# A change to a kernel

A Trainium2 kernel in raw Bass. Each change is traced through the code before it is run; then its result is given, and at the end why.

## The inputs

From the reference program:

~~~python
kernel_name = 'mk_conv_seq_d2_conv_nchw512_0d2925'
_drawn_inputs = setup_inputs
def setup_inputs(seed: int = 0):
    np.random.seed(seed)
    _w = jnp.asarray
    def _rec_inputs():
        import jax
        import jax.numpy as jnp
        _gk = jax.random.key(seed)
        x = 7.22e-05 + 1 * jax.random.normal(jax.random.fold_in(_gk, 1), (4, 512, 64, 64), jnp.float32)
        return x
    x = _rec_inputs()
    def _L0_conv_setup():
        import jax, jax.numpy as jnp
        import numpy as np
        B, C, H, W = (4, 512, 64, 64)
        CI = C // 4
        key = jax.random.key(seed)
        ks = jax.random.split(key, 9)
        s = 1.0 / np.sqrt(C)
        si = 1.0 / np.sqrt(CI)
        return {'x': jax.random.normal(ks[0], (B, C, H, W), dtype=jnp.float32), 'wq': jax.random.uniform(ks[1], (CI, C), jnp.float32, -s, s), 'bq': jax.random.uniform(ks[2], (CI,), jnp.float32, -s, s), 'wk': jax.random.uniform(ks[3], (CI, C), jnp.float32, -s, s), 'bk': jax.random.uniform(ks[4], (CI,), jnp.float32, -s, s), 'wv': jax.random.uniform(ks[5], (CI, C), jnp.float32, -s, s), 'bv': jax.random.uniform(ks[6], (CI,), jnp.float32, -s, s), 'wo': jax.random.uniform(ks[7], (C, CI), jnp.float32, -si, si), 'bo': jax.random.uniform(ks[8], (C,), jnp.float32, -si, si)}
    _L0_conv_all = _L0_conv_setup()
    _L0_conv_in = {k: v for k, v in _L0_conv_all.items() if k in ('wq', 'bq', 'wk', 'bk', 'wv', 'bv', 'wo', 'bo', )}
    del _L0_conv_all
    def _L1_conv_setup():
        import jax, jax.numpy as jnp
        import numpy as np
        CB = 4
        CD = 128
        key = jax.random.key(seed)
        kx, kw = jax.random.split(key)
        x = jax.random.normal(kx, (8, 512, 128, 128), dtype=jnp.float32)
        wc = jax.random.normal(kw, (CB, CD, CD), dtype=jnp.float32) * 0.02
        return {'x': x, 'wc': wc}
    _L1_conv_all = _L1_conv_setup()
    _L1_conv_in = {k: v for k, v in _L1_conv_all.items() if k in ('wc', )}
    del _L1_conv_all
    return {
        "x": x,
        "L0_conv_wq": _L0_conv_in["wq"],
        "L0_conv_bq": _L0_conv_in["bq"],
        "L0_conv_wk": _L0_conv_in["wk"],
        "L0_conv_bk": _L0_conv_in["bk"],
        "L0_conv_wv": _L0_conv_in["wv"],
        "L0_conv_bv": _L0_conv_in["bv"],
        "L0_conv_wo": _L0_conv_in["wo"],
        "L0_conv_bo": _L0_conv_in["bo"],
        "L1_conv_wc": _L1_conv_in["wc"],
    }
def setup_inputs(seed=0):
    import zlib
    import numpy as np
    out = dict(_drawn_inputs(seed))
    spreads = {}
    factors = {'L0_conv_bq': 4.046, 'L0_conv_bk': 8.0, 'L0_conv_bv': 3.607}
    for name, (base, spread) in spreads.items():
        noise = np.random.default_rng([zlib.crc32(name.encode()), seed]).standard_normal(out[name].shape)
        drawn = base * np.exp(spread * noise) if base else spread * noise
        out[name] = jnp.asarray(drawn.astype(out[name].dtype))
    for name, factor in factors.items():
        out[name] = (out[name] * factor).astype(out[name].dtype)
    return out
~~~

## The kernel

This version passes the check below. Parts that the changes do not touch are left out, as marked.

~~~python
import concourse.bass as bass
from concourse import mybir
from contextlib import ExitStack
def attention_conv_kernel(nc: bass.Bass, x: bass.AP, wq: bass.AP, bq: bass.AP, wk: bass.AP,
                          bk: bass.AP, wv: bass.AP, bv: bass.AP, wo: bass.AP, bo: bass.AP,
                          wc: bass.AP, out: bass.AP):
    fp32 = mybir.dt.float32
    fp32r = mybir.dt.float32r
    ALU = mybir.AluOpType
    ACT = mybir.ActivationFunctionType
    AX = mybir.AxisListType
    B, C, H, W = x.shape
    N = H * W
    P = 128
    CT = C // P
    QC = 512
    CHUNKS = N // QC
    PAIRS = N // P // 2
    PT = QC // P
    RING = 4
    SPLIT_AT = PAIRS // 2 - 2
    assert wq.shape[0] == P and wc.shape[1] == P and PAIRS == 2 * CHUNKS and PAIRS >= 8
# ... lines 23 to 25 left out
    with ctx:
        def sb(name, shape, dt=fp32):
            return ctx.enter_context(nc.sbuf_tensor(name, shape, dt))
        def sem(name):
            return ctx.enter_context(nc.semaphore(name))
        wT_hi = sb("wT_hi", [P, 3, CT, P], fp32r)
        wT_lo = sb("wT_lo", [P, 3, CT, P], fp32r)
        M_sb = sb("M_sb", [P, CT, P])
        woM = sb("woM", [P, CT, P])
# ... lines 35 to 37 left out
        bo_c = sb("bo_c", [P, CT])
        y_bias = sb("y_bias", [P, CT])
        ident = sb("ident", [P, P])
        ones = sb("ones", [P, P])
        s_sb = sb("s_sb", [P, PAIRS, 2, QC])
        w_nat = s_sb[:, 0:2, :, :].rearrange("p a b n -> p (a b) n")
        wo_nat = s_sb[:, 2, 0, :].rearrange("p (g c) -> p g c", g=CT)
        x_raw = sb("x_raw", [P, CT, QC])
        xs_hi = sb("xs_hi", [P, CT, QC], fp32r)
        xs_lo = sb("xs_lo", [P, CT, QC], fp32r)
        k_hi = sb("k_hi", [P, N], fp32r)
        k_lo = sb("k_lo", [P, N], fp32r)
        v_nat = sb("v_nat", [P, PAIRS, P])
        v_hi = sb("v_hi", [P, PAIRS, P], fp32r)
        v_lo = sb("v_lo", [P, PAIRS, P], fp32r)
        q_hi = sb("q_hi", [P, QC], fp32r)
        q_lo = sb("q_lo", [P, QC], fp32r)
        p_nat = sb("p_nat", [P, RING, QC])
        p_hi = sb("p_hi", [P, RING, QC], fp32r)
        p_lo = sb("p_lo", [P, RING, QC], fp32r)
        max_sb = sb("max_sb", [P, QC])
        max_col = sb("max_col", [P, PT])
        max_all = sb("max_all", [P, QC])
        sum_sb = sb("sum_sb", [P, QC])
        sum2_sb = sb("sum2_sb", [P, QC])
        rsum_col = sb("rsum_col", [P, PT])
        rsum_all = sb("rsum_all", [P, QC])
        diag = sb("diag", [P, PT, P])
        a_sb = sb("a_sb", [P, QC])
        def bank(name, shape):
            return ctx.enter_context(nc.psum_tensor(name, shape, fp32))
        s_ps = bank("s_ps", [P, 2, 2, QC])
        pv_ps = bank("pv_ps", [P, QC])
        p_ps = bank("p_ps", [P, QC])
# ... lines 72 to 78 stand in the diff
        consts_ready = sem("consts_ready")
        ident_zero = sem("ident_zero")
        m_ready = sem("m_ready")
        setup_ps = sem("setup_ps")
        setup_hi = sem("setup_hi")
        setup_saved = sem("setup_saved")
        xkv_loaded = [sem(f"xkv_loaded{t}") for t in range(CHUNKS)]
        xq_loaded = sem("xq_loaded")
        xy_loaded = sem("xy_loaded")
        y_stored = sem("y_stored")
        xkv_hi = sem("xkv_hi")
        xkv_lo = sem("xkv_lo")
        xkv_used = sem("xkv_used")
        k_ready = sem("k_ready")
        k_hi_done = sem("k_hi_done")
        k_lo_done = sem("k_lo_done")
        v_hi_done = sem("v_hi_done")
        v_lo_done = sem("v_lo_done")
        v_nat_done = sem("v_nat_done")
        xq_hi = sem("xq_hi")
        xq_lo = sem("xq_lo")
        q_ready = sem("q_ready")
        q_hi_done = sem("q_hi_done")
        q_lo_done = sem("q_lo_done")
        s_ready = sem("s_ready")
        s_saved = sem("s_saved")
        max_done = sem("max_done")
        maxt_ready = sem("maxt_ready")
        maxcol_done = sem("maxcol_done")
        maxdiag_done = sem("maxdiag_done")
        maxb_ready = sem("maxb_ready")
        maxb_saved = sem("maxb_saved")
        sub_done = sem("sub_done")
        expn_done = sem("expn_done")
        exps_done = sem("exps_done")
        p_lo_done = sem("p_lo_done")
# ... lines 115 to 120 stand in the diff
        rsumb_ready = sem("rsumb_ready")
        rsum_saved = sem("rsum_saved")
        a_done = sem("a_done")
        y_ready = sem("y_ready")
        y_saved = sem("y_saved")
# ... lines 126 to 132 stand in the diff
            sp.sem_inc(y_stored, START)
            for n, w in enumerate((wq, wk, wv)):
                sp.dma_start(w_nat[:, n, :], w).then_inc(w_loaded, 16)
            sp.dma_start(wo_nat, wo.rearrange("(g p) c -> p g c", p=P)).then_inc(w_loaded, 16)
            sp.dma_start(M_sb[:, :, :], wc.rearrange("g j k -> j g k")).then_inc(w_loaded, 16)
            for column, bias in ((bq_c, bq), (bk_c, bk), (bv_c, bv)):
                sp.dma_start(column[:, :], bias.rearrange("(p a) -> p a", a=1)).then_inc(w_loaded, 16)
            for g in range(CT):
                sp.dma_start(bo_c[:, g:g + 1], bo[g * P:(g + 1) * P].rearrange("(p a) -> p a", a=1))\
                  .then_inc(w_loaded, 16)
            def x_chunk(b, t):
                return x_v[:, bass.ds(b, 1), :, bass.ds(t * QC, QC)].rearrange("p a c n -> p (a c) n")
            def load_kv(b, n):
                sp.dma_start(s_sb[:, 2 * n:2 * n + 2, :, :].rearrange("p a b n -> p (a b) n"),
                             x_chunk(b, n)).then_inc(xkv_loaded[n], 16)
            def load_q(b, t):
                sp.dma_start(x_raw[:, :, :], x_chunk(b, t)).then_inc(xq_loaded, 16)
            def load_y(b, t):
                sp.dma_start(x_raw[:, :, :], x_chunk(b, t)).then_inc(xy_loaded, 16)
            def store(b, t, g):
# ... lines 153 to 184 stand in the diff
            sp.wait_ge(y_stored, START + 16 * B * CHUNKS)
        @block.tensor
        def _(pe):
            pe.sem_inc(q_ready, START)
            pe.wait_ge(w_loaded, 16 * LOADS)
            pe.wait_ge(consts_ready, 2)
            for n in range(3):
                if n:
                    pe.wait_ge(setup_saved, n)
                for c in range(CT):
                    mm = pe.transpose(max_ps[:, c * P:(c + 1) * P], w_nat[:, n, c * P:(c + 1) * P],
                                      ident[:, :])
                mm.then_inc(setup_ps, 1)
            pe.wait_ge(m_ready, 1)
            for g in range(CT):
                pe.wait_ge(setup_saved, 3 + g)
                pe.matmul(max_ps[:, 0:P], wo_nat[:, g, :], M_sb[:, g, :], start=True, stop=True)\
                  .then_inc(setup_ps, 1)
            pe.wait_ge(setup_saved, 3 + CT)
            for g in range(CT):
                pe.matmul(max_ps[:, g:g + 1], woM[:, g, :], bv_c[:, :], start=True, stop=False)
                mm = pe.matmul(max_ps[:, g:g + 1], M_sb[:, g, :], bo_c[:, g:g + 1],
                               start=False, stop=True)
            mm.then_inc(setup_ps, 1)
            pe.wait_ge(setup_saved, SETUP_STEPS)
            def split_product(o, a_lo, a_hi, b_lo, b_hi, start, stop, **more):
                pe.matmul(o, a_lo, b_hi, start=start, stop=False, **more)
                pe.matmul(o, a_hi, b_lo, start=False, stop=False, **more)
                return pe.matmul(o, a_hi, b_hi, start=False, stop=stop, **more)
            def keys_values(t, n):
                u = t % 2
                if t >= 2:
                    pe.wait_ge(k_lo_done, n - 1)
                    pe.wait_ge(v_lo_done, n - 1)
                    pe.wait_ge(v_nat_done, n - 1)
                for c in range(CT):
                    pe.wait_ge(xkv_lo, CT * n + c + 1)
                    x_lo, x_hi = xs_lo[:, c, :], xs_hi[:, c, :]
                    mm = split_product(s_ps[:, u, 0, :], wT_lo[:, 1, c, :], wT_hi[:, 1, c, :], x_lo, x_hi,
                                       start=(c == 0), stop=(c == CT - 1))
                    if c == CT - 1:
                        mm.then_inc(k_ready, 1)
                    for k in range(PT):
                        block_k = slice(k * P, (k + 1) * P)
                        mm = split_product(s_ps[:, u, 1, block_k], x_lo[:, block_k], x_hi[:, block_k],
                                           wT_lo[:, 2, c, :], wT_hi[:, 2, c, :],
                                           start=(c == 0 and k == 0), stop=(c == CT - 1),
                                           skip_group_check=True)
                    mm.then_inc(xkv_used, 1)
            def queries(g):
                for c in range(CT):
                    pe.wait_ge(xq_lo, CT * g + c + 1)
                    mm = split_product(q_ps, wT_lo[:, 0, c, :], wT_hi[:, 0, c, :], xs_lo[:, c, :],
                                       xs_hi[:, c, :], start=(c == 0), stop=(c == CT - 1))
                mm.then_inc(q_ready, 1)
            def scores(p, g):
                if p >= 2:
                    pe.wait_ge(s_saved, PAIRS * g + p - 1)
                for h in range(2):
                    keys = slice((2 * p + h) * P, (2 * p + h + 1) * P)
                    mm = split_product(s_ps[:, p % 2, h, :], k_lo[:, keys], k_hi[:, keys],
                                       q_lo[:, :], q_hi[:, :], start=True, stop=True)
                mm.then_inc(s_ready, 1)
            def values(p, g):
                r = p % RING
                pe.wait_ge(expn_done, PAIRS * g + p + 1)
                pe.matmul(pv_ps[:, :], v_nat[:, p, :], p_nat[:, r, :], start=(p == 0), stop=False)
                pe.wait_ge(p_lo_done, PAIRS * g + p + 1)
                split_product(pv_ps[:, :], v_lo[:, p, :], v_hi[:, p, :], p_lo[:, r, :], p_hi[:, r, :],
                              start=False, stop=(p == LAST)).then_inc(pv_done, 1)
            def max_transpose(g):
                pe.wait_ge(max_done, 2 * PAIRS * (g + 1))
                for k in range(PT):
                    mm = pe.transpose(max_t[:, k, :], max_sb[:, k * P:(k + 1) * P], ident[:, :])
                mm.then_inc(maxt_ready, 1)
            def max_broadcast(g):
                pe.wait_ge(maxdiag_done, g + 1)
# ... lines 262 to 342 stand in the diff
        @block.scalar
        def _(act):
            act.sem_inc(y_saved, START)
            def split_x_kv(t, image, n):
                act.wait_ge(xkv_loaded[t], 16 * (image + 1))
                for c in range(CT):
                    if t:
                        act.wait_ge(xkv_used, CT * (n - 1) + c + 1)
                    act.activation(xs_hi[:, c, :], s_sb[:, 2 * t + c // 2, c % 2, :], ACT.Copy)\
                       .then_inc(xkv_hi, 1)
            def keys_values(t, n):
                u = t % 2
                act.wait_ge(k_ready, n + 1)
                act.activation(k_hi[:, t * QC:(t + 1) * QC], s_ps[:, u, 0, :], ACT.Identity,
                               bias=bk_c[:, :]).then_inc(k_hi_done, 1)
                v_blocks = s_ps[:, u, 1, :].rearrange("p (a h c) -> p a h c", h=2, c=P)
                act.wait_ge(xkv_used, CT * (n + 1))
                act.activation(v_hi[:, 2 * t:2 * t + 2, :], v_blocks[:, :, 1, :], ACT.Copy)\
                   .then_inc(v_hi_done, 1)
                act.activation(v_nat[:, 2 * t:2 * t + 2, :], v_blocks[:, :, 0, :], ACT.Copy)\
                   .then_inc(v_nat_done, 1)
            def split_x(c, g):
                act.wait_ge(xq_loaded, 16 * (g + 1))
                act.activation(xs_hi[:, c, :], x_raw[:, c, :], ACT.Copy).then_inc(xq_hi, 1)
            def queries(g):
                act.wait_ge(q_ready, START + g + 1)
                act.activation(q_hi[:, :], q_ps, ACT.Identity, bias=bq_c[:, :]).then_inc(q_hi_done, 1)
            def scores(p, g, over=None):
                act.wait_ge(s_ready, PAIRS * g + p + 1)
                if over is not None:
                    act.wait_ge(exps_done, PAIRS * over + p + 1)
                act.activation(s_sb[:, p, :, :], s_ps[:, p % 2, :, :], ACT.Copy).then_inc(s_saved, 1)
            def exp_whole(p, g):
                act.wait_ge(sub_done, PAIRS * g + p + 1)
                if p >= RING:
                    act.wait_ge(pv_done, PAIRS * g + p - RING + 1)
                    act.wait_ge(sum_done, PAIRS * g + p - RING + 1)
                act.activation(p_nat[:, p % RING, :], s_sb[:, p, 0, :], ACT.Exp).then_inc(expn_done, 1)
            def exp_split(p, g):
                act.activation(p_hi[:, p % RING, :], s_sb[:, p, 1, :], ACT.Exp)
                if p:
                    act.wait_ge(sum2_done, PAIRS * g + p)
                act.activation(p_ps[:, :], s_sb[:, p, 1, :], ACT.Exp).then_inc(exps_done, 1)
# ... lines 386 to 392 stand in the diff
                        scores(p - 1, g + 1, over=g)
                    exp_split(p, g)
                    if project and SPLIT_AT <= p < SPLIT_AT + CT:
                        split_x(p - SPLIT_AT, g + 2)
                    if renew is not None and p % 2 == 1:
                        t = p // 2
                        if t:
                            keys_values(t - 1, g + 1 + t - 1)
                        split_x_kv(t, renew, g + 1 + t)
                if ahead:
                    scores(LAST, g + 1, over=g)
                if project:
# ... lines 405 to 420 stand in the diff
                for p in range(PAIRS):
                    scores(p, g0)
# ... lines 423 to 439 stand in the diff
        @block.gpsimd
        def _(pool):
            pool.memset(ones[:, :], 1.0).then_inc(consts_ready, 1)
            pool.memset(ident[:, :], 0.0).then_inc(ident_zero, 1)
            pool.wait_ge(ident_zero, 1)
            pool.affine_select(out=ident[:, :], in_=ident[:, :], compare_op=ALU.not_equal, fill=1.0,
                               base=0, pattern=[[-1, P]], channel_multiplier=1).then_inc(consts_ready, 1)
            def split_x(c, g):
                pool.wait_ge(xq_hi, CT * g + c + 1)
                pool.tensor_tensor(xs_lo[:, c, :], x_raw[:, c, :], xs_hi[:, c, :].bitcast(fp32),
                                   ALU.subtract).then_inc(xq_lo, 1)
            def chunk(g, project):
                pool.wait_ge(maxb_saved, g + 1)
                for p in range(PAIRS):
                    pool.tensor_tensor(s_sb[:, p, :, :], s_sb[:, p, :, :],
                                       max_all[:, None, :].broadcast_to([P, 2, QC]), ALU.subtract)\
                        .then_inc(sub_done, 1)
                if project:
                    for c in range(CT):
                        split_x(c, g + 2)
            with pool.Fori(0, B) as b:
                g0 = b * CHUNKS
                for g in (g0, g0 + 1):
                    for c in range(CT):
                        split_x(c, g)
                with pool.Fori(0, CHUNKS - 2) as t:
                    chunk(g0 + t, True)
                chunk(g0 + CHUNKS - 2, False)
                chunk(g0 + CHUNKS - 1, False)
        @block.vector
        def _(dve):
            dve.sem_inc(a_done, START)
            dve.wait_ge(consts_ready, 2)
            dve.wait_ge(w_loaded, 16 * LOADS)
            for g in range(CT):
                add = dve.tensor_tensor(M_sb[:, g, :], M_sb[:, g, :], ident[:, :], ALU.add)
            add.then_inc(m_ready, 1)
            for n in range(3):
                dve.wait_ge(setup_ps, n + 1)
                hi = wT_hi[:, n, :, :].rearrange("p c o -> p (c o)")
                dve.tensor_copy(hi, max_ps[:, :]).then_inc(setup_hi, 1)
                dve.wait_ge(setup_hi, n + 1)
                dve.tensor_tensor(wT_lo[:, n, :, :].rearrange("p c o -> p (c o)"), max_ps[:, :],
                                  hi.bitcast(fp32), ALU.subtract).then_inc(setup_saved, 1)
            for g in range(CT):
                dve.wait_ge(setup_ps, 4 + g)
                dve.tensor_copy(woM[:, g, :], max_ps[:, 0:P]).then_inc(setup_saved, 1)
            dve.wait_ge(setup_ps, 4 + CT)
            dve.tensor_copy(y_bias[:, :], max_ps[:, 0:CT]).then_inc(setup_saved, 1)
            def split_x_kv(t, n):
                for c in range(CT):
                    dve.wait_ge(xkv_hi, CT * n + c + 1)
                    dve.tensor_tensor(xs_lo[:, c, :], s_sb[:, 2 * t + c // 2, c % 2, :],
                                      xs_hi[:, c, :].bitcast(fp32), ALU.subtract).then_inc(xkv_lo, 1)
            def keys_values(t, n):
                u = t % 2
                dve.wait_ge(k_hi_done, n + 1)
                cols = slice(t * QC, (t + 1) * QC)
                dve.scalar_tensor_tensor(out=k_lo[:, cols], in0=s_ps[:, u, 0, :], scalar=bk_c[:, :],
                                         in1=k_hi[:, cols].bitcast(fp32), op0=ALU.add,
                                         op1=ALU.subtract).then_inc(k_lo_done, 1)
                dve.wait_ge(v_hi_done, n + 1)
                dve.wait_ge(v_nat_done, n + 1)
                v_blocks = s_ps[:, u, 1, :].rearrange("p (a h c) -> p a h c", h=2, c=P)
                dve.tensor_tensor(v_lo[:, 2 * t:2 * t + 2, :], v_blocks[:, :, 1, :],
                                  v_hi[:, 2 * t:2 * t + 2, :].bitcast(fp32), ALU.subtract)\
                   .then_inc(v_lo_done, 1)
            def queries(g):
                dve.wait_ge(q_hi_done, g + 1)
# ... lines 509 to 515 stand in the diff
                if p == 0 and h == 0:
                    dve.tensor_copy(max_ps[:, :], tile).then_inc(max_done, 1)
                    return
                dve.wait_ge(max_done, 2 * (PAIRS * g + p) + h)
                to = max_sb if (p == LAST and h == 1) else max_ps
                dve.tensor_tensor(to[:, :], tile, max_ps[:, :], ALU.max).then_inc(max_done, 1)
            def sum_whole(p, g):
                dve.wait_ge(expn_done, PAIRS * g + p + 1)
                tile = p_nat[:, p % RING, :]
                if p == 0:
# ... lines 526 to 533 stand in the diff
                    dve.wait_ge(pv_done, PAIRS * g + p - RING + 1)
                dve.tensor_tensor(p_lo[:, p % RING, :], p_ps[:, :], p_hi[:, p % RING, :].bitcast(fp32),
                                  ALU.subtract).then_inc(p_lo_done, 1)
            def sum_split(p, g):
                if p == 0:
                    dve.tensor_copy(sum2_sb[:, :], p_ps[:, :]).then_inc(sum2_done, 1)
                    return
# ... lines 541 to 546 stand in the diff
                   .then_inc(done, 1)
            def max_columns(g):
                dve.wait_ge(maxt_ready, g + 1)
                dve.tensor_reduce(max_col[:, :], max_t, AX.X, ALU.max).then_inc(maxcol_done, 1)
                dve.wait_ge(maxcol_done, g + 1)
                to_diagonal(max_col, maxdiag_done)
            def rsum_columns(g, ahead):
                dve.wait_ge(sumc_ready, g + 1)
                dve.reciprocal(rsum_col[:, :], sum_ps[:, 0:PT]).then_inc(rsumcol_done, 1)
                dve.wait_ge(rsumcol_done, g + 1)
# ... lines 557 to 608 stand in the diff
_INS = ["x", "L0_conv_wq", "L0_conv_bq", "L0_conv_wk", "L0_conv_bk", "L0_conv_wv", "L0_conv_bv",
        "L0_conv_wo", "L0_conv_bo", "L1_conv_wc"]
def kernel(**inputs):
    import numpy as _np
    import concourse.bacc as _bacc
    from concourse import mybir as _mybir
    from concourse.bass_utils import run_bass_kernel_spmd as _run
    nc = _bacc.Bacc("TRN2", target_bir_lowering=False, num_devices=1)
    arrays, args = {}, []
    for name in _INS:
        a = _np.ascontiguousarray(inputs[name])
        arrays[f"in_{name}_dram"] = a
        args.append(nc.dram_tensor(f"in_{name}_dram", a.shape, _mybir.dt.from_np(a.dtype),
                                   kind="ExternalInput").ap())
    shape = tuple(inputs["x"].shape)
    out = nc.dram_tensor("out_dram", shape, _mybir.dt.float32, kind="ExternalOutput").ap()
    attention_conv_kernel(nc, *args, out)
    r = _run(nc, [arrays], core_ids=[0])
    return r.results[0]["out_dram"]
~~~

## The check

Each version is built for the chip and then run in the instruction-level simulator with its race detector on. The run must end, and the outputs must be finite and agree with the reference within bounds. A version can fail by a data race, a semaphore race, a deadlock, NaN or inf, wrong values, a read of memory that it has not written, or a refusal by the build. The simulator fills memory that was never written with NaN and refuses most reads of bytes that still belong to an earlier tile.

## Change 1, to the kernel above

~~~diff
--- before.py
+++ after.py
@@ -72,7 +72,7 @@
         sum_ps = bank("sum_ps", [P, QC])
         max_ps = bank("max_ps", [P, QC])
         q_ps = s_ps[:, 0, 0, :]
-        y_ps = [s_ps[:, 0, 1, :], s_ps[:, 1, 0, :], s_ps[:, 1, 1, :], s_ps[:, 0, 0, :]]
+        y_ps = [s_ps[:, 0, 1, :], s_ps[:, 0, 0, :], s_ps[:, 1, 0, :], s_ps[:, 1, 1, :]]
         max_t = max_ps[:, :].rearrange("p (k j) -> p k j", k=PT)
         diag_row = diag[:, :, :].rearrange("p k j -> p (k j)")
         w_loaded = sem("w_loaded")
@@ -115,6 +115,7 @@
         pv_done = sem("pv_done")
         sum_done = sem("sum_done")
         sum2_done = sem("sum2_done")
+        total_done = sem("total_done")
         sumc_ready = sem("sumc_ready")
         rsumcol_done = sem("rsumcol_done")
         rsumdiag_done = sem("rsumdiag_done")
@@ -126,7 +127,8 @@
         SETUP_STEPS = 3 + CT + 1
         LOADS = 5 + 3 + CT
         LAST = PAIRS - 1
-        START = 1
+        MAX_LAG = 5
+        START = CT
         block = ctx.enter_context(nc.Block())
         @block.sync
         def _(sp):
@@ -153,32 +155,43 @@
                 sp.wait_ge(y_saved, START + CT * (g + 1))
                 sp.dma_start(out_v[:, bass.ds(b, 1), :, bass.ds(t * QC, QC)]
                              .rearrange("p a c n -> p (a c) n"), x_raw[:, :, :]).then_inc(y_stored, 16)
-            def image(b, last):
-                g0 = b * CHUNKS
-                sp.wait_ge(y_stored, START + 16 * g0)
+            def first_queries(b, g0):
                 load_q(b, 0)
                 sp.wait_ge(xq_lo, CT * (g0 + 1))
                 load_q(b, 1)
-                with sp.Fori(0, CHUNKS - 2) as t:
+            def image(b, last):
+                g0 = b * CHUNKS
+                sp.wait_ge(xq_lo, CT * (g0 + 2))
+                sp.wait_ge(y_stored, START + 16 * g0)
+                load_q(b, 2)
+                with sp.Fori(1, CHUNKS - 2) as t:
                     g = g0 + t
+                    sp.wait_ge(y_stored, START + 16 * (g - 1))
                     sp.wait_ge(xq_lo, CT * (g + 2))
-                    sp.wait_ge(y_stored, START + 16 * g)
                     load_q(b, t + 2)
                     sp.wait_ge(xq_lo, CT * (g + 3))
-                    load_y(b, t)
-                    store(b, t, g)
+                    load_y(b, t - 1)
+                    store(b, t - 1, g - 1)
                 for t in range(CHUNKS - 2, CHUNKS):
                     g = g0 + t
-                    sp.wait_ge(y_stored, START + 16 * g)
-                    load_y(b, t)
+                    sp.wait_ge(y_stored, START + 16 * (g - 1))
+                    load_y(b, t - 1)
                     if t == CHUNKS - 1 and not last:
                         for n in range(CHUNKS):
                             sp.wait_ge(exps_done, PAIRS * g + 2 * n + 2)
                             load_kv(b + 1, n)
-                    store(b, t, g)
+                    store(b, t - 1, g - 1)
+                g = g0 + CHUNKS - 1
+                sp.wait_ge(y_stored, START + 16 * g)
+                if not last:
+                    first_queries(b + 1, g0 + CHUNKS)
+                    sp.wait_ge(xq_lo, CT * (g0 + CHUNKS + 2))
+                load_y(b, CHUNKS - 1)
+                store(b, CHUNKS - 1, g)
             sp.wait_ge(setup_saved, SETUP_STEPS)
             for n in range(CHUNKS):
                 load_kv(0, n)
+            first_queries(0, 0)
             with sp.Fori(0, B - 1) as b:
                 image(b, False)
             image(B - 1, True)
@@ -262,81 +275,88 @@
                 pe.matmul(max_ps[:, :], ones[:, :], diag_row, start=True, stop=True)\
                   .then_inc(maxb_ready, 1)
             def sum_columns(g):
-                pe.wait_ge(sum_done, PAIRS * (g + 1))
-                pe.wait_ge(sum2_done, PAIRS * (g + 1))
+                pe.wait_ge(total_done, g + 1)
                 for k in range(PT):
-                    queries_k = slice(k * P, (k + 1) * P)
-                    pe.matmul(sum_ps[:, k:k + 1], sum_sb[:, queries_k], ones[:, 0:1],
-                              start=True, stop=False)
-                    mm = pe.matmul(sum_ps[:, k:k + 1], sum2_sb[:, queries_k], ones[:, 0:1],
-                                   start=False, stop=True)
+                    mm = pe.matmul(sum_ps[:, k:k + 1], sum_sb[:, k * P:(k + 1) * P], ones[:, 0:1],
+                                   start=True, stop=True)
                 mm.then_inc(sumc_ready, 1)
             def rsum_broadcast(g):
                 pe.wait_ge(rsumdiag_done, g + 1)
                 pe.matmul(sum_ps[:, :], ones[:, :], diag_row, start=True, stop=True)\
                   .then_inc(rsumb_ready, 1)
-            def chunk(g, ahead, project, renew):
+            def second_layer(c, g):
+                if g is not None:
+                    if c == 0:
+                        pe.wait_ge(xy_loaded, 16 * (g + 1))
+                        pe.wait_ge(a_done, START + g + 1)
+                    pe.matmul(y_ps[c], M_sb[:, c, :], x_raw[:, c, :], start=True, stop=False)
+                    pe.matmul(y_ps[c], woM[:, c, :], a_sb[:, :], start=False, stop=True)\
+                      .then_inc(y_ready, 1)
+            def between(y, maximum, total):
+                second_layer(0, y)
+                if maximum is not None:
+                    max_transpose(maximum)
+                    pe.wait_ge(q_lo_done, maximum + 1)
+                if total is not None:
+                    sum_columns(total)
+                second_layer(1, y)
+                if maximum is not None:
+                    pe.wait_ge(s_saved, PAIRS * (maximum + 1))
+                    max_broadcast(maximum)
+                second_layer(2, y)
+                if total is not None:
+                    rsum_broadcast(total)
+                second_layer(3, y)
+            def chunk(g, ahead, project, renew, y):
                 if ahead:
                     pe.wait_ge(q_lo_done, g + 2)
-                    pe.wait_ge(y_saved, START + CT * g)
-                elif renew:
-                    pe.wait_ge(y_saved, START + CT * g)
                 pe.wait_ge(a_done, START + g)
                 for p in range(PAIRS):
                     if ahead:
+                        if p < 2:
+                            pe.wait_ge(y_saved, START + CT * (g - 1 if y else g) - 2 * (1 - p))
                         scores(p, g + 1)
                     if p:
                         values(p - 1, g)
                         if renew and p % 2 == 0:
                             keys_values(p // 2 - 1, g + 1 + p // 2 - 1)
+                if ahead or project:
+                    pe.wait_ge(s_saved, PAIRS * (g + 2) - 1)
                 if project:
-                    pe.wait_ge(s_saved, PAIRS * (g + 2) - 1)
                     queries(g + 2)
                 values(LAST, g)
-                if ahead:
-                    max_transpose(g + 1)
-                sum_columns(g)
                 if renew:
                     keys_values(CHUNKS - 1, g + CHUNKS)
                     pe.wait_ge(k_lo_done, g + 1 + CHUNKS)
                     pe.wait_ge(v_lo_done, g + 1 + CHUNKS)
                     pe.wait_ge(v_nat_done, g + 1 + CHUNKS)
-                if ahead:
-                    pe.wait_ge(s_saved, PAIRS * (g + 2))
-                pe.wait_ge(xy_loaded, 16 * (g + 1))
-                pe.matmul(y_ps[0], M_sb[:, 0, :], x_raw[:, 0, :], start=True, stop=False)
-                if ahead:
-                    max_broadcast(g + 1)
-                pe.matmul(y_ps[1], M_sb[:, 1, :], x_raw[:, 1, :], start=True, stop=False)
-                rsum_broadcast(g)
-                if project:
-                    pe.wait_ge(q_lo_done, g + 3)
-                for c in range(2, CT):
-                    pe.matmul(y_ps[c], M_sb[:, c, :], x_raw[:, c, :], start=True, stop=False)
-                pe.wait_ge(a_done, START + g + 1)
-                for c in range(CT):
-                    pe.matmul(y_ps[c], woM[:, c, :], a_sb[:, :], start=False, stop=True)\
-                      .then_inc(y_ready, 1)
-            def image(b, last):
-                g0 = b * CHUNKS
-                pe.wait_ge(k_lo_done, g0 + CHUNKS)
-                pe.wait_ge(y_saved, START + CT * g0)
+                between(g - 1 if y else None, g + 1 if ahead else None, g)
+            def first_scores(g0, y):
                 queries(g0)
                 pe.wait_ge(q_lo_done, g0 + 1)
-                pe.wait_ge(v_lo_done, g0 + CHUNKS)
-                pe.wait_ge(v_nat_done, g0 + CHUNKS)
                 for p in range(PAIRS):
                     scores(p, g0)
                 pe.wait_ge(s_saved, PAIRS * (g0 + 1) - 1)
                 queries(g0 + 1)
-                max_transpose(g0)
-                max_broadcast(g0)
-                with pe.Fori(0, CHUNKS - 2) as t:
-                    chunk(g0 + t, True, True, False)
-                chunk(g0 + CHUNKS - 2, True, False, False)
-                chunk(g0 + CHUNKS - 1, False, False, not last)
+                between(y, g0, None)
+            def image(b, last):
+                g0 = b * CHUNKS
+                chunk(g0, True, True, False, False)
+                with pe.Fori(1, CHUNKS - 2) as t:
+                    chunk(g0 + t, True, True, False, True)
+                chunk(g0 + CHUNKS - 2, True, False, False, True)
+                chunk(g0 + CHUNKS - 1, False, False, not last, True)
+                pe.wait_ge(y_saved, START + CT * (g0 + CHUNKS - 1))
+                if not last:
+                    first_scores(g0 + CHUNKS, g0 + CHUNKS - 1)
+                else:
+                    between(g0 + CHUNKS - 1, None, None)
             for t in range(CHUNKS):
                 keys_values(t, t)
+            pe.wait_ge(k_lo_done, CHUNKS)
+            pe.wait_ge(v_lo_done, CHUNKS)
+            pe.wait_ge(v_nat_done, CHUNKS)
+            first_scores(0, None)
             with pe.Fori(0, B - 1) as b:
                 image(b, False)
             image(B - 1, True)
@@ -386,7 +406,22 @@
             def max_broadcast(g):
                 act.wait_ge(maxb_ready, g + 1)
                 act.activation(max_all[:, :], max_ps[:, :], ACT.Copy).then_inc(maxb_saved, 1)
-            def chunk(g, ahead, project, renew):
+            def second_layer(c, g):
+                if g is not None:
+                    act.wait_ge(y_ready, CT * g + c + 1)
+                    act.activation(x_raw[:, c, :], y_ps[c], ACT.Gelu, bias=y_bias[:, c:c + 1])\
+                       .then_inc(y_saved, 1)
+            def between(y, maximum, total):
+                second_layer(0, y)
+                second_layer(1, y)
+                if maximum is not None:
+                    max_broadcast(maximum)
+                second_layer(2, y)
+                if total is not None:
+                    act.wait_ge(rsumb_ready, total + 1)
+                    act.activation(rsum_all[:, :], sum_ps[:, :], ACT.Copy).then_inc(rsum_saved, 1)
+                second_layer(3, y)
+            def chunk(g, ahead, project, renew, y):
                 for p in range(PAIRS):
                     exp_whole(p, g)
                     if ahead and p:
@@ -405,16 +440,8 @@
                     queries(g + 2)
                 if renew is not None:
                     keys_values(CHUNKS - 1, g + CHUNKS)
-                if ahead:
-                    max_broadcast(g + 1)
-                act.wait_ge(rsumb_ready, g + 1)
-                act.activation(rsum_all[:, :], sum_ps[:, :], ACT.Copy).then_inc(rsum_saved, 1)
-                for c in range(CT):
-                    act.wait_ge(y_ready, CT * g + c + 1)
-                    act.activation(x_raw[:, c, :], y_ps[c], ACT.Gelu, bias=y_bias[:, c:c + 1])\
-                       .then_inc(y_saved, 1)
-            def image(b, last):
-                g0 = b * CHUNKS
+                between(g - 1 if y else None, g + 1 if ahead else None, g)
+            def first_scores(g0, y):
                 for c in range(CT):
                     split_x(c, g0)
                 queries(g0)
@@ -423,17 +450,25 @@
                     if p < CT:
                         split_x(p, g0 + 1)
                 queries(g0 + 1)
-                max_broadcast(g0)
-                with act.Fori(0, CHUNKS - 2) as t:
-                    chunk(g0 + t, True, True, None)
-                chunk(g0 + CHUNKS - 2, True, False, None)
-                chunk(g0 + CHUNKS - 1, False, False, None if last else b + 1)
+                between(y, g0, None)
+            def image(b, last):
+                g0 = b * CHUNKS
+                chunk(g0, True, True, None, False)
+                with act.Fori(1, CHUNKS - 2) as t:
+                    chunk(g0 + t, True, True, None, True)
+                chunk(g0 + CHUNKS - 2, True, False, None, True)
+                chunk(g0 + CHUNKS - 1, False, False, None if last else b + 1, True)
+                if not last:
+                    first_scores(g0 + CHUNKS, g0 + CHUNKS - 1)
+                else:
+                    between(g0 + CHUNKS - 1, None, None)
             act.wait_ge(setup_saved, SETUP_STEPS)
             for t in range(CHUNKS):
                 split_x_kv(t, 0, t)
                 if t:
                     keys_values(t - 1, t - 1)
             keys_values(CHUNKS - 1, CHUNKS - 1)
+            first_scores(0, None)
             with act.Fori(0, B - 1) as b:
                 image(b, False)
             image(B - 1, True)
@@ -509,7 +544,8 @@
                 dve.scalar_tensor_tensor(out=q_lo[:, :], in0=q_ps, scalar=bq_c[:, :],
                                          in1=q_hi[:, :].bitcast(fp32), op0=ALU.add,
                                          op1=ALU.subtract).then_inc(q_lo_done, 1)
-            def running_max(p, h, g):
+            def running_max(i, g):
+                p, h = divmod(i, 2)
                 if h == 0:
                     dve.wait_ge(s_saved, PAIRS * g + p + 1)
                 tile = s_sb[:, p, h, :]
@@ -526,8 +562,7 @@
                     dve.tensor_copy(sum_ps[:, :], tile).then_inc(sum_done, 1)
                     return
                 dve.wait_ge(sum_done, PAIRS * g + p)
-                to = sum_sb if p == LAST else sum_ps
-                dve.tensor_tensor(to[:, :], tile, sum_ps[:, :], ALU.add).then_inc(sum_done, 1)
+                dve.tensor_tensor(sum_ps[:, :], tile, sum_ps[:, :], ALU.add).then_inc(sum_done, 1)
             def rest_of_split(p, g):
                 dve.wait_ge(exps_done, PAIRS * g + p + 1)
                 if p >= RING:
@@ -541,6 +576,11 @@
                 dve.wait_ge(sum2_done, PAIRS * g + p)
                 dve.tensor_tensor(sum2_sb[:, :], p_ps[:, :], sum2_sb[:, :], ALU.add)\
                    .then_inc(sum2_done, 1)
+            def total(g):
+                dve.wait_ge(sum_done, PAIRS * (g + 1))
+                dve.wait_ge(sum2_done, PAIRS * (g + 1))
+                dve.tensor_tensor(sum_sb[:, :], sum_ps[:, :], sum2_sb[:, :], ALU.add)\
+                   .then_inc(total_done, 1)
             def to_diagonal(column, done):
                 dve.tensor_tensor(diag[:, :, :], ident[:, None, :].broadcast_to([P, PT, P]),
                                   column[:, :, None].broadcast_to([P, PT, P]), ALU.mult)\
@@ -557,52 +597,62 @@
                 if ahead:
                     dve.wait_ge(maxb_ready, g + 2)
                 to_diagonal(rsum_col, rsumdiag_done)
-            def normalise(g):
+            def normalise(g, y):
                 dve.wait_ge(rsum_saved, g + 1)
-                dve.wait_ge(pv_done, PAIRS * (g + 1))
+                if y:
+                    dve.wait_ge(y_ready, CT * g)
                 dve.tensor_tensor(a_sb[:, :], pv_ps[:, :], rsum_all[:, :], ALU.mult).then_inc(a_done, 1)
-            def chunk(g, ahead, project, renew):
+            def chunk(g, ahead, project, renew, y):
+                steps = 0
                 for p in range(PAIRS):
+                    until = min(2 * p, p * (2 * PAIRS - MAX_LAG) // LAST) if ahead else 0
                     sum_whole(p, g)
-                    if ahead and p:
-                        running_max(p - 1, 0, g + 1)
+                    if steps < until:
+                        running_max(steps, g + 1)
+                        steps += 1
                     rest_of_split(p, g)
-                    if ahead and p:
-                        running_max(p - 1, 1, g + 1)
+                    if steps < until:
+                        running_max(steps, g + 1)
+                        steps += 1
                     sum_split(p, g)
                     if renew and p % 2 == 1:
                         t = p // 2
                         if t:
                             keys_values(t - 1, g + 1 + t - 1)
                         split_x_kv(t, g + 1 + t)
+                if renew:
+                    keys_values(CHUNKS - 1, g + CHUNKS)
                 if ahead:
-                    running_max(LAST, 0, g + 1)
-                    running_max(LAST, 1, g + 1)
+                    for i in range(steps, 2 * PAIRS):
+                        running_max(i, g + 1)
+                total(g)
                 if project:
                     queries(g + 2)
                 if ahead:
                     max_columns(g + 1)
-                if renew:
-                    keys_values(CHUNKS - 1, g + CHUNKS)
                 rsum_columns(g, ahead)
-                normalise(g)
+                normalise(g, y)
+            def first_scores(g0):
+                queries(g0)
+                for i in range(2 * PAIRS):
+                    running_max(i, g0)
+                queries(g0 + 1)
+                max_columns(g0)
             def image(b, last):
                 g0 = b * CHUNKS
-                queries(g0)
-                for p in range(PAIRS):
-                    for h in range(2):
-                        running_max(p, h, g0)
-                queries(g0 + 1)
-                max_columns(g0)
-                with dve.Fori(0, CHUNKS - 2) as t:
-                    chunk(g0 + t, True, True, False)
-                chunk(g0 + CHUNKS - 2, True, False, False)
-                chunk(g0 + CHUNKS - 1, False, False, not last)
+                chunk(g0, True, True, False, False)
+                with dve.Fori(1, CHUNKS - 2) as t:
+                    chunk(g0 + t, True, True, False, True)
+                chunk(g0 + CHUNKS - 2, True, False, False, True)
+                chunk(g0 + CHUNKS - 1, False, False, not last, True)
+                if not last:
+                    first_scores(g0 + CHUNKS)
             for t in range(CHUNKS):
                 split_x_kv(t, t)
                 if t:
                     keys_values(t - 1, t - 1)
             keys_values(CHUNKS - 1, CHUNKS - 1)
+            first_scores(0)
             with dve.Fori(0, B - 1) as b:
                 image(b, False)
             image(B - 1, True)
~~~

### Trace

1. Hunks in order.
 - `y_ps` is reordered: `y_ps[1]` becomes `s_ps[:, 0, 0, :]`, the region also named `q_ps`.
 - `total_done` is added; `START` goes from 1 to `CT`; `MAX_LAG = 5` is new.
 - sync: `first_queries` is split out, and `load_y` and `store` lag one chunk. This touches `x_raw`, `xq_lo`, `y_stored`, `xy_loaded`.
 - tensor: `sum_columns` reads only `sum_sb`; `second_layer`, `between` and `first_scores` are new; y waits move; the second layer of chunk g-1 runs at the end of chunk g.
 - scalar: the same `between`, with Gelu writing `x_raw` and `max_all`/`rsum_all` copies interleaved.
 - vector: `running_max` takes a step index; `total` is added; `normalise` drops the `pv_done` wait and gains a `y_ready` wait; `queries` and `max_columns` follow `total`.

2. Numbers: C = 512, N = 4096, so CT = 4, CHUNKS = 8, PAIRS = 16, LAST = 15, SPLIT_AT = 6, START = 4. `s_ps` holds 2·2·512 fp32 per partition, four banks. `y_ps[0]` is (0,1), `y_ps[1]` is (0,0), `y_ps[2]` is (1,0), `y_ps[3]` is (1,1).

3. Does `x_raw` survive the new sync order? In image 0, `load_q(0)`, wait `xq_lo` 4, `load_q(1)`, wait 8, `load_q(2)`. At t=1: `y_stored` START+0, `xq_lo` 12, `load_q(3)`, `xq_lo` 16, `load_y(0)`, and the store waits `y_saved` START+4. At t=5: `y_stored` START+64, `load_q(7)`, `xq_lo` 32, `load_y(4)`. At t=6 and 7, `load_y(5)` and `load_y(6)` follow stores 4 and 5. At the end, `y_stored` START+112, then `first_queries(1, 8)`, `xq_lo` 40, `load_y(7)`. Each load follows the last reader or store of the buffer; closed by those waits.

4. Do the early `scores` overwrite y banks? In chunk g with y, p=0 waits `START + CT*(g-1) - 2`: for g=2 that is 6, two Gelus of chunk 0's layer, exactly `y_ps[0]` and `y_ps[1]`, the two banks of `s_ps[:, 0]`. p=1 waits 8, all four. Chunk 0 has y false and waits 2 then 4 at g=0, which the initial START meets. The reordering of `y_ps` fits this, and these waits close it.

5. Chunk 7 has lost the `elif renew` wait on `y_saved`. `keys_values(0, 8)` first writes `s_ps[:, 0]` at p=2, after `xkv_lo`, which follows `xkv_hi`, issued by ScalarE after its four Gelus of chunk 6's `between`. The Trainium skill says the ScalarE queue is strict FIFO, so the increment comes after those reads. The chain closes it.

6. `normalise` without `pv_done`: `rsum_saved` follows `rsumb_ready`, a matmul issued after `values(LAST, g)`. The skill states that matmuls complete in program order, so `pv_ps` is final. `a_sb` is rewritten only after `y_ready` CT·g, hence after layer g-1 has read it.

7. `total` reads `sum_ps` (PSUM) and `sum2_sb` (SBUF), one PSUM input, legal on VectorE, and writes `sum_sb`. `sum_columns` waits `total_done` g+1 before it reads `sum_sb` and overwrites `sum_ps`. The running maximum: `until` at p=15 is min(30, 27) = 27, and at any p is at most 2p, so step i uses pair i//2 below p, whose `s_saved` the step awaits; the remainder runs in the tail. Closed by the per-pair wait and the `max_done` chain.

8. `y_ps[1]` is `q_ps`. Who last wrote and reads that bank when `second_layer(1, y)` starts? In chunk g with project, TensorE runs `queries(g + 2)` into `q_ps`, then `values(LAST, g)`, then `between(g - 1, g + 1, g)`. The readers are ScalarE `act.activation(q_hi[:, :], q_ps, ...)` and VectorE `scalar_tensor_tensor(out=q_lo..., in0=q_ps...)`, which increments `q_lo_done`.

9. Which value of `q_lo_done` marks those reads? VectorE `queries(g)` waits `q_hi_done` g+1 and increments `q_lo_done` to g+1. The chunk's opening `pe.wait_ge(q_lo_done, g + 2)` therefore covers query index g+1. Index g+2 needs g+3, the value of the removed line `pe.wait_ge(q_lo_done, g + 3)`. `between` has `pe.wait_ge(q_lo_done, maximum + 1)` with maximum = g+1, which is g+2. In chunk 1 it waits 3, already met at the chunk's start, while the reads of query 3 end at 4.

10. Does another wait supply the order? Chunk 1 on TensorE between `queries(3)` and `second_layer(1, 0)`:
 - `values(15, 1)`: `expn_done` and `p_lo_done`, increments that ScalarE and VectorE make ahead of their `queries(3)`.
 - `second_layer(0, 0)`: `xy_loaded` 16 and `a_done` START+1. `load_y(0)` waits only `xq_lo` 16, GpSimd's split of x, which feeds `queries(3)` and precedes it.
 - `max_transpose(2)`: `max_done` 96, issued by VectorE before its `queries(3)`.
 - `sum_columns(1)`: `total_done` 2; in VectorE's chunk `total(g)` stands before `queries(g + 2)`.
 None follows the `q_ps` reads. `max_broadcast(2)` does, through `maxdiag_done` after `max_columns`, yet it stands after `second_layer(1, y)`.

11. So in chunk 1 the matmul `pe.matmul(y_ps[c], M_sb[:, c, :], x_raw[:, c, :], start=True, ...)` with c=1 writes the bank that VectorE may still read for `q_lo[3]`, and that ScalarE may still read for `q_hi[3]`. Chunk 0 and the first `first_scores` have y None, so chunk 1 is the first trip with the conflict; it repeats for t = 2 to 5. At an image change the same `between(7, 8, None)` waits 9 while `queries(9)` needs 10. Chunk 6 does not project, and its wait of 8 suffices there.

12. Could a hang come first? The wait on g+2 is always met. `y_ready` CT·g in `normalise` needs `second_layer(3)`, which follows `rsum_broadcast`, fed by `rsum_columns` ahead of `normalise`. `rsum_columns` needs `maxb_ready`, which TensorE issues before `rsum_broadcast`. `xy_loaded` for layer 7 needs `xq_lo` 40, which the `first_scores` splits on ScalarE and GpSimd supply before their `between`. No cycle.

13. Apart from `w_loaded`, which is awaited only at its total `16 * LOADS`, semaphore values rise in order, one producer per count after START's initial increment. Nothing printed adds a second meeting increment.

14. Ranking: the unordered write of `y_ps[1]` over `q_ps` in chunk 1 stands in the program on every schedule, since no wait links it to the reads. Wrong q values are only a possible consequence. The forecast is a data race on PSUM, with a bank conflict possible in the same place.

Verdict before the run: it fails with a data race (chance of passing: 4 in 100).

### Result

The version failed with a data race.

~~~text
PsumBankConflict: PSUM bank conflict (core 0): PE WRITE(s_ps) and the earlier Activation READ(s_ps) both use PSUM bank 0, partitions 0-31, and nothing orders them: the earlier instruction is Activation instruction #223 and engine PE is only synchronized with Activation instructions through #222.
Prior Instruction I-4665 : ACT Activation wait:S[q_ready]>=R[Activation_tmp_4662] out=[dt.float32r@q_hi_set:[[512, 128], [1, 512]]] in=[dt.float32@s_ps_set:[[2048, 128], [1, 512]], dt.float32@bq_c_set:[[1, 128], [1, 1]], 1, 0] func=ActivationFunctionType.Identity  update:S[q_hi_done]++1
Current Instruction I-1760 :  PE Matmult out=[dt.float32@s_ps_set:[[2048, 128], [1, 512]]] in=[dt.float32@x_raw_set+512:[[2048, 128], [1, 512]], dt.float32@M_sb_set+128:[[512, 128], [1, 128]]] start_tensor_calc=True stop_tensor_calc=False tile_size=(128, 128) tile_position=(0, 0) 
~~~

## Why change 1 failed

Another version passed the same check. Against the failing version:

~~~diff
--- before.py
+++ after.py
@@ -292,11 +292,12 @@
                     pe.matmul(y_ps[c], M_sb[:, c, :], x_raw[:, c, :], start=True, stop=False)
                     pe.matmul(y_ps[c], woM[:, c, :], a_sb[:, :], start=False, stop=True)\
                       .then_inc(y_ready, 1)
-            def between(y, maximum, total):
+            def between(y, maximum, total, projected):
                 second_layer(0, y)
                 if maximum is not None:
                     max_transpose(maximum)
-                    pe.wait_ge(q_lo_done, maximum + 1)
+                    if projected:
+                        pe.wait_ge(q_lo_done, maximum + 2)
                 if total is not None:
                     sum_columns(total)
                 second_layer(1, y)
@@ -330,7 +331,7 @@
                     pe.wait_ge(k_lo_done, g + 1 + CHUNKS)
                     pe.wait_ge(v_lo_done, g + 1 + CHUNKS)
                     pe.wait_ge(v_nat_done, g + 1 + CHUNKS)
-                between(g - 1 if y else None, g + 1 if ahead else None, g)
+                between(g - 1 if y else None, g + 1 if ahead else None, g, project)
             def first_scores(g0, y):
                 queries(g0)
                 pe.wait_ge(q_lo_done, g0 + 1)
@@ -338,7 +339,7 @@
                     scores(p, g0)
                 pe.wait_ge(s_saved, PAIRS * (g0 + 1) - 1)
                 queries(g0 + 1)
-                between(y, g0, None)
+                between(y, g0, None, True)
             def image(b, last):
                 g0 = b * CHUNKS
                 chunk(g0, True, True, False, False)
@@ -350,7 +351,7 @@
                 if not last:
                     first_scores(g0 + CHUNKS, g0 + CHUNKS - 1)
                 else:
-                    between(g0 + CHUNKS - 1, None, None)
+                    between(g0 + CHUNKS - 1, None, None, False)
             for t in range(CHUNKS):
                 keys_values(t, t)
             pe.wait_ge(k_lo_done, CHUNKS)
~~~

Change 1 makes `y_ps[1]` equal `s_ps[:, 0, 0, :]`, which is also `q_ps`. In chunk g TensorE runs `queries(g + 2)` into that bank; ScalarE (`q_hi`) and then VectorE (`q_lo`) read it. `second_layer(1, y)` then overwrites it after `pe.wait_ge(q_lo_done, maximum + 1)`. With maximum = g+1 that is g+2, already met at the chunk's start; the pending reads end at g+3. In chunk 1: 3 against 4.

The message names this pair: the `q_hi` Identity from `s_ps`, and a matmul with `x_raw_set+512` and `M_sb_set+128`, both c = 1. Synchronization through #222 likely ends at the preceding `scores(LAST, g + 1)`, ordered through `s_saved` and `max_done`.

Before change 1 the aliasing bank was `y_ps[3]`, written after `q_lo_done` g+3. The repair waits `maximum + 2`, that is 4; VectorE's read follows `q_hi_done`, so both reads are covered: a cure. The deciding rule is the message's: both accesses use bank 0, partitions 0-31, "and nothing orders them".

A chip is exposed too (not run): the PSUM page says overlapping engine accesses to one bank and quadrant raise `PSUM_COLLISION` and give wrong reads. VectorE issues `queries` right after `total`, which releases TensorE, so overlap is likely.

The trace in hindsight. The forecast was right. Steps 9 to 11 decided it: 3 awaited, 4 needed in chunk 1, and 9 against 10 at the image change; the recount agrees. Step 10 has one false detail: "`load_y(0)` waits only `xq_lo` 16". The sync queue first waits `y_stored` START and `xq_lo` 12 too; neither follows the `q_ps` reads, so its finding stands. Step 12 has a loose detail as well: GpSimd has no `first_scores` or `between`; it makes the splits behind `xq_lo` 40 at the head of its image loop, before its first `chunk`, so the absence of a cycle stands. The message settles the ScalarE half of step 11; its VectorE half is not named there and rests on the code. The image-change case named in step 11 is absent from the passing version, which waits 10. That version's pass leaves no checker fault in the orders closed by steps 3 to 7 and 12.

To carry over. When a reordered list of PSUM views makes an earlier entry alias another buffer, recompute the semaphore count that marks the last read of that buffer, and check that it is awaited before the entry's new place in the queue.
